# A change to a kernel

A Trainium2 kernel in Tile for eight cores. Each change is traced through the code before it is run; then its result is given, and at the end why.

## The inputs

From the reference program:

~~~python
kernel_name = 'mk_prb_d1_jaxref_r8_21286a'
~~~

The reference program's inputs, by name, type and shape, before any split over the cores:

~~~text
L0_attn_x: bfloat16 [4, 1024, 128]
L0_attn_Wqkv: bfloat16 [128, 384]
L0_attn_Wproj: bfloat16 [128, 128]
L0_ffn_Wg: bfloat16 [128, 512]
L0_ffn_bg: bfloat16 [512]
L0_ffn_Wu: bfloat16 [128, 512]
L0_ffn_bu: bfloat16 [512]
L0_ffn_Wd: bfloat16 [512, 128]
L0_ffn_bd: bfloat16 [128]
L0_ffn_Wq: bfloat16 [128, 512]
L0_ffn_keys: bfloat16 [4, 64, 2, 64]
L0_ffn_down_embed: bfloat16 [512, 128]
L0_ffn_up_embed: bfloat16 [512, 128]
~~~

## The kernel

This version passes the check below. Lines that stand in the diff are not repeated here, as marked.

~~~python
import numpy as np
import ml_dtypes
import concourse.bass as bass
import concourse.tile as tile
from concourse import mybir
BF = mybir.dt.bfloat16
F32 = mybir.dt.float32
I32 = mybir.dt.int32
ALU = mybir.AluOpType
ACTF = mybir.ActivationFunctionType
AX = mybir.AxisListType
ET = mybir.EngineType
NH, DH, C = 16, 8, 128
T = 1024
NKT = 8
SCALE = 1.0 / float(np.sqrt(8.0))
LIMIT = 75.0 * float(np.sqrt(8.0))
def input_shard_spec():
    return {"L0_attn_x": (("core_a", "core_b"), None, None)}
# ... lines 20 to 26 stand in the diff
    sin = np.tile(np.repeat(np.sin(fr), 2, axis=0), (NH, 1))
    rope = np.stack([cos, sin], axis=1)
    par = np.repeat(np.array([[0.0], [1.0]], np.float32), NH, axis=1)
    return con.astype(bf), rope.astype(bf), par.astype(bf)
def kernel(tc: tile.TileContext, ins: dict, outs: list) -> None:
    nc = tc.nc
    out = outs[0]
    con_np, rope_np, par_np = _tables()
    con_d = nc.inline_tensor(con_np, name="c_con")
    rope_d = nc.inline_tensor(rope_np, name="c_rope")
    par_d = nc.inline_tensor(par_np, name="c_par")
    eng = {ET.PE, ET.Activation, ET.DVE, ET.Pool, ET.SP}
    with (
        tc.sbuf_pool(name="const", bufs=1) as cp,
# ... lines 41 to 58 stand in the diff
        nc.sync.dma_start(out=down[:], in_=ins["L0_ffn_down_embed"].rearrange("(p a) d -> p a d", a=4))
        wq = cp.tile([128, 512], BF, name="wq")
        nc.sync.dma_start(out=wq[:], in_=ins["L0_ffn_Wq"][:, :])
        rope = cp.tile([128, 2, T], BF, name="rope")
        nc.sync.dma_start(out=rope[:], in_=rope_d[:])
        keys = cp.tile([128, 2, 128], BF, name="keys")
        nc.sync.dma_start(out=keys[:], in_=ins["L0_ffn_keys"].rearrange("h k p n -> (h k) (p n)").rearrange("(a r) f -> r a f", a=2))
        wg = cp.tile([128, 512], BF, name="wg")
        nc.sync.dma_start(out=wg[:], in_=ins["L0_ffn_Wg"][:, :])
        bgu = cp.tile([128, 8], BF, name="bgu")
        nc.sync.dma_start(out=bgu[:, 0:4], in_=ins["L0_ffn_bg"].rearrange("(p a) -> p a", a=4))
        nc.sync.dma_start(out=bgu[:, 4:8], in_=ins["L0_ffn_bu"].rearrange("(p a) -> p a", a=4))
        wu = cp.tile([128, 512], BF, name="wu")
        nc.sync.dma_start(out=wu[:], in_=ins["L0_ffn_Wu"][:, :])
        wd = cp.tile([128, 4, 128], BF, name="wd")
        nc.sync.dma_start(out=wd[:], in_=ins["L0_ffn_Wd"].rearrange("(p a) d -> p a d", a=4))
        up = cp.tile([128, 4, 128], BF, name="up")
        nc.sync.dma_start(out=up[:], in_=ins["L0_ffn_up_embed"].rearrange("(p a) d -> p a d", a=4))
        par_sp = nc.sync.partition_id() % 2
        par_act = nc.scalar.partition_id() % 2
        par_dve = nc.vector.partition_id() % 2
        parow = cp.tile([1, NH], BF, name="parow")
        nc.sync.dma_start(out=parow[:], in_=par_d[bass.ds(par_sp, 1)])
        xo = cp.tile([128, 4, C], BF, name="xo")
        xov = ins["L0_attn_x"][0].rearrange("(g p two) c -> two p g c", two=2, p=128)
        nc.sync.dma_start(out=xo[:], in_=xov[bass.ds(par_sp, 1)].rearrange("o p g c -> (o p) g c"))
        wproj = cp.tile([128, 128], BF, name="wproj")
        nc.sync.dma_start(out=wproj[:], in_=ins["L0_attn_Wproj"][:, :])
        bd = cp.tile([128, 128], BF, name="bd")
        nc.sync.dma_start(out=bd[:], in_=ins["L0_ffn_bd"][:].unsqueeze(0).to_broadcast([128, 128]))
        eps = cp.tile([128, 1], F32, name="eps")
        nc.vector.memset(eps[:], 1e-5)
        wz = cp.tile([128, 512], BF, name="wz")
        nc.vector.memset(wz[:], 0.0)
        xnT = cp.tile([128, T + 8], BF, name="xnT")
        nc.gpsimd.memset(xnT[:, 0:1], 0.0)
# ... lines 95 to 113 stand in the diff
        keysT = cp.tile([128, 256], BF, name="keysT")
        wqs = cp.tile([128, 4, 128], BF, name="wqs")
        wqk = cp.tile([128, 512], BF, name="wqk")
        bcol = cp.tile([128, 8], F32, name="bcol")
        def stats(hf):
            ks = slice(hf * 4, hf * 4 + 4)
            for kt in range(hf * 4, hf * 4 + 4):
# ... lines 121 to 170 stand in the diff
        q1 = wp.tile([128, 512], BF, name="q1")
        q2 = wp.tile([128, 512], BF, name="q2")
        qr = cp.tile([128, 512], BF, name="qr")
# ... lines 174 to 180 stand in the diff
        pus = {}
        def do_ht(c):
            ph = msp.tile([128, 512], F32, name="ph", tag="ms")
            nc.tensor.matmul(ph[:], lhsT=downT[:, c, :], rhs=xoT, start=True, stop=True)
            nc.scalar.activation(out=se[:, c, :], in_=ph[:], func=ACTF.Silu)
        def do_g(c):
            pg = msp.tile([128, 512], F32, name="pg", tag="ms")
            nc.tensor.matmul(pg[:], lhsT=wg4[:, c, :], rhs=xoT, start=True, stop=True)
            sg = cp.tile([128, 512], BF, name=f"sg{c}")
            nc.scalar.activation(out=sg[:], in_=pg[:], func=ACTF.Silu, bias=bcol[:, c : c + 1])
            sgs[c] = sg
        def do_u(c):
            pu = msp.tile([128, 512], F32, name="pu", tag="ms")
            nc.tensor.matmul(pu[:], lhsT=wu4[:, c, :], rhs=xoT, start=True, stop=True)
# ... lines 195 to 201 stand in the diff
            nc.tensor.matmul(kb, lhsT=wrot[:, 128:256], rhs=xnT[:, s], start=True, stop=True)
        def k_rope(hf, ka, kb):
            s = slice(hf * 512, hf * 512 + 512)
            nc.vector.tensor_tensor(out=k1[:, s], in0=ka, in1=rope[:, 0, s], op=ALU.mult)
            nc.vector.tensor_tensor(out=k2[:, s], in0=kb, in1=rope[:, 1, s], op=ALU.mult)
            nc.vector.tensor_tensor(out=kT[:, s], in0=k1[:, s], in1=k2[:, s], op=ALU.add)
        def v_mm(hf, pv):
            for j in range(4):
                kt = hf * 4 + j
                nc.tensor.matmul(pv[:, j, :, :].rearrange("p h d -> p (h d)"), lhsT=xnT[:, kt * 128 : kt * 128 + 128], rhs=wqkv[:, 256:384], start=True, stop=True)
        def v_ev(hf, pv):
            nc.vector.tensor_copy(out=vaug[:, hf * 4 : hf * 4 + 4, :, 0:8], in_=pv[:])
        do_ht(0)
# ... lines 215 to 248 stand in the diff
                ps = slice(p * 64, p * 64 + 64)
                for h in range(4):
                    nc.tensor.matmul(pq[:, h * 64 : h * 64 + 64], lhsT=wqT[ps, h, :], rhs=keysT[ps, h * 64 : h * 64 + 64], start=True, stop=True)
                nc.vector.tensor_copy(out=wqk[:, p * 256 : p * 256 + 256], in_=pq[:])
        xb = cp.tile([128, 4, C], F32, name="xb")
        def do_xb():
            nc.gpsimd.tensor_tensor(out=xb[:], in0=xo[:], in1=bd[:].unsqueeze(1).to_broadcast([128, 4, 128]), op=ALU.add)
        ffn = cp.tile([128, 4, C], F32, name="ffn")
        S = [dict() for _ in range(4)]
        def xo_g(g):
            return xnT[:, g * 256 : g * 256 + 256].rearrange("c (i two) -> c i two", two=2)[:, :, 1]
        def e0(g):
            d = S[g]
            sim = msp.tile([128, 8, 64], F32, name="sim", tag="ms")
            nc.tensor.matmul(sim[:].rearrange("p a b -> p (a b)"), lhsT=xo_g(g), rhs=wqk[:], start=True, stop=True)
# ... lines 264 to 283 stand in the diff
            p8 = wp.tile([128, 4, 8], F32, name="p8")
            for h in range(4):
                nc.vector.max(out=p8[:, h, :], in_=d["pr"][:, h, :, :].rearrange("p a b -> p (a b)"))
            d["p8"] = p8
        def e2c(g):
            d = S[g]
            z = wp.tile([128, 4], F32, name="z")
            nc.vector.tensor_reduce(out=z[:], in_=d["p8"][:], axis=AX.X, op=ALU.add)
            d["z"] = z
        def e2d(g):
            d = S[g]
            rz = wp.tile([128, 4], F32, name="rz")
            nc.vector.reciprocal(out=rz[:], in_=d["z"][:])
            d["rz"] = rz
# ... lines 298 to 304 stand in the diff
            d["E"] = wp.tile([128, 4, 8, 64], F32, name="E")
            d["W"] = wp.tile([128, 4, 512], BF, name="W")
# ... lines 307 to 313 stand in the diff
            nc.vector.scalar_tensor_tensor(out=d["W"][:, h, :], in0=e2_, scalar=d["thr"][:, h : h + 1], in1=e2_, op0=ALU.is_ge, op1=ALU.mult, accum_out=d["ws"][:, h : h + 1])
# ... lines 315 to 334 stand in the diff
            tsl = slice(g * 128, g * 128 + 128)
            po = msp.tile([128, 128], F32, name="po", tag="ms")
            for c in range(4):
                nc.tensor.matmul(po[:], lhsT=act[:, c, tsl], rhs=wd[:, c, :], start=(c == 0), stop=False)
            for c in range(4):
                nc.tensor.matmul(po[:], lhsT=d["A"][:, c, :], rhs=up[:, c, :], start=False, stop=(c == 3))
            d["po"] = po
        def e6a(g):
            nc.vector.tensor_tensor(out=ffn[:, g, :], in0=S[g]["po"][:], in1=xb[:, g, :], op=ALU.add)
        ysl = cp.tile([128, 4, NH, DH], BF, name="ysl")
        flag = cp.tile([128, 1], I32, name="flag")
        G = {}
        def gd_pool():
            nc.gpsimd.memset(ysl[:], 0.0)
        def gd0():
            mqk = cp.tile([128, 2], F32, name="mqk")
            nc.vector.tensor_reduce(out=mqk[:, 0:1], in_=qr[:], axis=AX.X, op=ALU.max, apply_absolute_value=True)
            G["mqk"] = mqk
        def gd1():
            nc.vector.tensor_reduce(out=G["mqk"][:, 1:2], in_=kT[:], axis=AX.X, op=ALU.max, apply_absolute_value=True)
        def gd2():
            bnd = cp.tile([128, 128], BF, name="bnd")
            nc.vector.tensor_tensor(out=bnd[:], in0=G["mqk"][:, 0:1].to_broadcast([128, 128]), in1=G["mqk"][:, 1:2].to_broadcast([128, 128]), op=ALU.mult)
            pbn = msp.tile([128, NH], F32, name="pbn", tag="ms")
            nc.tensor.matmul(pbn[:], lhsT=bnd[:], rhs=hm, start=True, stop=True)
            bmx = cp.tile([128, 1], F32, name="bmx")
            nc.vector.tensor_reduce(out=bmx[:], in_=pbn[:], axis=AX.X, op=ALU.max)
            nc.vector.tensor_scalar(out=flag[:], in0=bmx[:], scalar1=LIMIT, scalar2=None, op0=ALU.is_gt)
        def gd_if():
            rv = nc.values_load(flag[0:1, 0:1], engines=[ET.PE, ET.Activation, ET.DVE, ET.Pool, ET.SP], min_val=0, max_val=1)
            with tc.If(rv > 0):
                cm = cp.tile([128, 256], BF, name="cm")
                nc.gpsimd.memset(cm[:], 0.0)
                nc.gpsimd.affine_select(out=cm[:], in_=cm[:], pattern=[[-1, 256]], compare_op=ALU.is_ge, fill=-1e30, base=1, channel_multiplier=2)
                pad = cp.tile([1, NH], BF, name="pad")
                nc.gpsimd.tensor_scalar(out=pad[:], in0=parow[:], scalar1=1e30, scalar2=-1e30, op0=ALU.mult, op1=ALU.add)
                on1 = cp.tile([1, 128], BF, name="on1")
# ... lines 372 to 378 stand in the diff
                        rm = wp.tile([128, 2], F32, name="rm")
                        sls = []
                        for i, (a, w) in enumerate(halves):
                            sl = msp.tile([128, 512], F32, name="sl", tag="ms")
                            last = a + w == n
                            nc.tensor.matmul(sl[:, 0:w], lhsT=qh[:, g, :], rhs=kT[:, a : a + w], start=True, stop=False, skip_group_check=True)
                            if last:
                                nc.tensor.matmul(sl[:, w - 256 : w], lhsT=ident, rhs=cm[:], start=False, stop=(a > 0), skip_group_check=True)
                            if a == 0:
                                nc.tensor.matmul(sl[:, 0:1], lhsT=on1[:], rhs=pad[:, 0:1], start=False, stop=True, skip_group_check=True)
                            nc.vector.tensor_reduce(out=rm[:, i : i + 1], in_=sl[:, 0:w], axis=AX.X, op=ALU.max)
                            sls.append(sl)
                        nm = wp.tile([128, 1], F32, name="nm")
                        nc.vector.tensor_reduce(out=nm[:], in_=rm[:, 0 : len(halves)], axis=AX.X, op=ALU.max)
                        nc.vector.tensor_scalar(out=nm[:], in0=nm[:], scalar1=-SCALE, scalar2=None, op0=ALU.mult)
                        pe = wp.tile([128, 1024], BF, name="pe")
                        for sl, (a, w) in zip(sls, halves):
                            nc.scalar.activation(out=pe[:, a : a + w], in_=sl[:, 0:w], func=ACTF.Exp, scale=SCALE, bias=nm[:])
                        pT = msp.tile([128, 8, 128], BF, name="pT", tag="ms")
                        for kt in range(2 * g + 2):
                            nc.tensor.transpose(out=pT[:, kt, :], in_=pe[:, kt * 128 : kt * 128 + 128], identity=ident)
                        pS = wp.tile([128, 8, 128], BF, name="pS")
                        nc.scalar.copy(out=pS[:, 0 : 2 * g + 2, :], in_=pT[:, 0 : 2 * g + 2, :])
                        py = msp.tile([128, 9], F32, name="py", tag="ms")
                        for kt in range(2 * g + 2):
                            nc.tensor.matmul(py[:], lhsT=pS[:, kt, :], rhs=vaug[:, kt, bass.ds(h, 1), :].rearrange("p o e -> p (o e)"), start=(kt == 0), stop=(kt == 2 * g + 1))
                        ry = wp.tile([128, 1], F32, name="ry")
                        nc.vector.reciprocal(out=ry[:], in_=py[:, 8:9])
                        nc.vector.tensor_scalar(out=ysl[:, g, bass.ds(h, 1), :].rearrange("p o e -> p (o e)"), in0=py[:, 0:8], scalar1=ry[:], scalar2=None, op0=ALU.mult)
        chunks = []
        for g in range(4):
            for kt in [2 * g, 2 * g + 1] + list(range(2 * g)):
                if kt == 2 * g + 1:
                    chunks.append((g, kt, 0, 16, 64))
                else:
                    chunks.append((g, kt, 0, 8, 0))
                    chunks.append((g, kt, 8, 16, 0))
        NCH = len(chunks)
        first_of = {}
        last_of = {}
        for n, ch in enumerate(chunks):
            first_of.setdefault(ch[0], n)
            last_of[ch[0]] = n
        scs, Ps, yas = {}, {}, {}
# ... lines 423 to 432 stand in the diff
            if q0 == 0:
# ... lines 434 to 440 stand in the diff
            Ps[n] = P
# ... lines 442 to 459 stand in the diff
            nc.vector.copy_predicated(out=yn, mask=flag[:].to_broadcast([128, 128]), data=ysl[:, g].rearrange("p h d -> p (h d)"))
            pyT = msp.tile([128, 128], BF, name="pyT", tag="ms")
            nc.tensor.transpose(out=pyT[:], in_=yn, identity=ident)
            yT = wp.tile([128, 128], BF, name="yT")
            nc.vector.tensor_copy(out=yT[:], in_=pyT[:])
            tl[g] = yT
        def t2(g):
            pf = msp.tile([128, 128], F32, name="pf", tag="ms")
            nc.tensor.matmul(pf[:], lhsT=tl[g][:], rhs=wproj[:], start=True, stop=True)
            res = cp.tile([128, C], BF, name=f"res{g}")
            nc.vector.tensor_tensor(out=res[:], in0=pf[:], in1=ffn[:, g, :], op=ALU.add)
            tl[g] = res
        ov = out.rearrange("b (g p par) c -> g p b (par c)", p=128, par=2)
        def send(g):
            every = cp.tile([128, 8, C], BF, name=f"every{g}")
            with tc.collective(replica_groups=[list(range(8))], shared_outs=[every[:]], sems=1) as cc:
                (recv,) = cc.sems
                inc = cc.remote_dma_broadcast_einops(every[:], tl[g][:], remote_sem=recv, repeat="R p f -> S p R f")
                cc.wait_inc(recv, inc, acquire=[every[:]])
            nc.sync.dma_start(out=ov[g], in_=every[:].rearrange("p (b par) c -> p b (par c)", par=2))
# ... lines 480 to 587 stand in the diff
        at(33, e5a, 3)
        at(34, e6, 3)
        at(34, e6a, 3)
        def lag(n):
            g, kt, lo, hi, q0 = chunks[n]
            return 3 if kt >= 2 * g else 0
        pend = []
        score(0)
        score(1)
        for n in range(NCH):
            expo(n)
            if n + 2 < NCH:
                score(n + 2)
            for f, a in fill.get(n - 0.5, []):
                f(*a)
            pend.append((n + lag(n), n))
            for item in sorted(pend):
                if item[0] <= n:
                    pvm(item[1])
                    pend.remove(item)
            for f, a in fill.get(n, []):
                f(*a)
        for item in sorted(pend):
            pvm(item[1])
        t0(3)
        t1(3)
        t2(3)
        send(3)
~~~

## The check

Each version is built for the chip and then run in the instruction-level simulator with its race detector on. The run must end, and the outputs must be finite and agree with the reference within bounds. A version can fail by a data race, a semaphore race, a deadlock, NaN or inf, wrong values, a read of memory that it has not written, or a refusal by the build. The simulator fills memory that was never written with NaN and refuses most reads of bytes that still belong to an earlier tile. Tile gives a tile its slot at its first write; tiles of one tag take their slots in the order in which the code first writes them, while other ready work may be reordered; a deadlock over slots is found when the kernel is built.

## Change 1, to the kernel above

~~~diff
--- before.py
+++ after.py
@@ -20,7 +20,8 @@
 def _tables():
     bf = ml_dtypes.bfloat16
     hm = (np.arange(128)[:, None] // DH == np.arange(NH)[None, :]).astype(np.float32)
-    con = np.concatenate([np.eye(128, dtype=np.float32), hm], axis=1)
+    hm8 = (np.arange(128)[:, None] % 64 // DH == np.arange(8)[None, :]).astype(np.float32)
+    con = np.concatenate([np.eye(128, dtype=np.float32), hm, hm8], axis=1)
     inv = 1.0 / 10000.0 ** (np.arange(0, DH, 2, dtype=np.float32) / DH)
     fr = np.arange(T, dtype=np.float32)[None, :] * inv[:, None]
     cos = np.tile(np.repeat(np.cos(fr), 2, axis=0), (NH, 1))
@@ -41,18 +42,19 @@
         tc.sbuf_pool(name="work", bufs=2) as wp,
         tc.sbuf_pool(name="pp", bufs=8) as ppool,
         tc.psum_pool(name="sc", bufs=2) as scp,
-        tc.psum_pool(name="ya", bufs=1) as yap,
-        tc.psum_pool(name="ms", bufs=3) as msp,
+        tc.psum_pool(name="ya", bufs=2) as yap,
+        tc.psum_pool(name="ms", bufs=2) as msp,
         tc.manual_schedule(engines=eng),
     ):
         x_sb = cp.tile([128, NKT, C], BF, name="x_sb")
         xv = ins["L0_attn_x"][0].rearrange("(p kt) c -> p kt c", kt=NKT)
         nc.sync.dma_start(out=x_sb[:, 0:4, :], in_=xv[:, 0:4, :])
         nc.scalar.dma_start(out=x_sb[:, 4:8, :], in_=xv[:, 4:8, :])
-        con = cp.tile([128, 128 + NH], BF, name="con")
+        con = cp.tile([128, 136 + NH], BF, name="con")
         nc.sync.dma_start(out=con[:], in_=con_d[:])
         ident = con[:, 0:128]
         hm = con[:, 128 : 128 + NH]
+        hm8 = con[:, 128 + NH : 136 + NH]
         wqkv = cp.tile([128, 384], BF, name="wqkv")
         nc.sync.dma_start(out=wqkv[:], in_=ins["L0_attn_Wqkv"][:, :])
         down = cp.tile([128, 4, 128], BF, name="down")
@@ -95,19 +97,18 @@
         vaug = cp.tile([128, NKT, NH, 9], BF, name="vaug")
         nc.gpsimd.memset(vaug[:, :, :, 8:9], 1.0)
         pz = [cp.tile([128, NH, 128], BF, name=f"pz{i}") for i in range(2)]
-        nc.gpsimd.memset(pz[0][:, :, 0:64], 0.0)
         wrot = cp.tile([128, 256], BF, name="wrot")
-        hmx = cp.tile([128, NH, 128], BF, name="hmx")
+        hmx = cp.tile([128, 8, 128], BF, name="hmx")
         dact = cp.tile([128, 1], F32, name="dact")
-        nc.scalar.activation(out=dact[:], in_=eps[:], func=ACTF.Sqrt)
+        nc.scalar.activation(out=dact[:], in_=eps[:], func=ACTF.Silu)
         dummy = scp.tile([128, 512], F32, name="dummy", tag="sc")
         def heat(n):
             for _ in range(n):
                 nc.tensor.matmul(dummy[:], lhsT=wz[:, 0:128], rhs=wz[:], start=True, stop=True)
         st = cp.tile([128, NKT, 6], F32, name="st")
         mv = cp.tile([128, NKT, 2], F32, name="mv")
-        sd = cp.tile([128, NKT], F32, name="sd")
         rstd = cp.tile([128, NKT], F32, name="rstd")
+        nmr = cp.tile([128, NKT], F32, name="nmr")
         xn = cp.tile([128, NKT, C], BF, name="xn")
         downT = cp.tile([128, 4, 128], BF, name="downT")
         wqT = cp.tile([128, 4, 128], BF, name="wqT")
@@ -121,50 +122,62 @@
                 nc.vector.bn_stats(out=st[:, kt, :], in_=x_sb[:, kt, :])
             for kt in range(hf * 4, hf * 4 + 4):
                 nc.vector.bn_aggr(out=mv[:, kt, :], in_=st[:, kt, :])
-            nc.scalar.activation(out=sd[:, ks], in_=mv[:, ks, 1], func=ACTF.Sqrt, bias=eps[:])
+            nc.gpsimd.tensor_scalar(out=rstd[:, ks], in0=mv[:, ks, 1], scalar1=1e-5, scalar2=-0.5, op0=ALU.add, op1=ALU.pow)
+            if hf == 0:
+                nc.gpsimd.tensor_tensor(out=nmr[:, ks], in0=mv[:, ks, 0], in1=rstd[:, ks], op=ALU.mult)
+                nc.gpsimd.tensor_scalar(out=nmr[:, ks], in0=nmr[:, ks], scalar1=-1.0, scalar2=None, op0=ALU.mult)
         def norm(kt, e):
             e.tensor_scalar(out=xn[:, kt, :], in0=x_sb[:, kt, :], scalar1=mv[:, kt, 0:1], scalar2=rstd[:, kt : kt + 1], op0=ALU.subtract, op1=ALU.mult)
-        heat(9)
-        stats(0)
-        pd = msp.tile([128, 4, 128], BF, name="pd", tag="ms")
-        for c in range(4):
-            nc.tensor.transpose(out=pd[:, c, :], in_=down[:, c, :], identity=ident)
-        heat(3)
-        nc.scalar.copy(out=downT[:], in_=pd[:])
+        def norm_act(kt):
+            nc.scalar.activation(out=xn[:, kt, :], in_=x_sb[:, kt, :], func=ACTF.Identity, scale=rstd[:, kt : kt + 1], bias=nmr[:, kt : kt + 1])
+        heat(5)
         wv2 = wqkv[:, 0:256].rearrange("p (i two) -> p i two", two=2)
         wr2 = wrot[:].rearrange("p (i two) -> p i two", two=2)
         nc.gpsimd.tensor_scalar(out=wr2[:, :, 0], in0=wv2[:, :, 1], scalar1=-1.0, scalar2=None, op0=ALU.mult)
         nc.gpsimd.tensor_copy(out=wr2[:, :, 1], in_=wv2[:, :, 0])
+        stats(0)
+        nc.gpsimd.tensor_copy(out=wqs[:].rearrange("d h (p n) -> d p h n", p=2), in_=wq[:].rearrange("d (p h n) -> d p h n", p=2, h=4))
         stats(1)
-        nc.vector.reciprocal(out=rstd[:, 0:4], in_=sd[:, 0:4])
-        norm(3, nc.gpsimd)
-        norm(0, nc.vector)
-        norm(1, nc.vector)
-        nc.vector.reciprocal(out=rstd[:, 4:8], in_=sd[:, 4:8])
+        pd = msp.tile([128, 4, 128], BF, name="pd", tag="ms")
+        for c in range(4):
+            nc.tensor.transpose(out=pd[:, c, :], in_=down[:, c, :], identity=ident)
+        nc.scalar.copy(out=downT[:], in_=pd[:])
+        norm_act(0)
+        norm_act(1)
+        norm(2, nc.vector)
+        norm(3, nc.vector)
         norm(7, nc.gpsimd)
-        norm(2, nc.vector)
         norm(4, nc.vector)
         norm(5, nc.vector)
         norm(6, nc.vector)
-        nc.scalar.activation(out=dact[:], in_=eps[:], func=ACTF.Silu)
-        pts = [msp.tile([128, 4, 128], BF, name="pt", tag="ms") for _ in range(2)]
-        heat(4)
-        for kt in (0, 1):
+        heat(2)
+        pw = scp.tile([128, 4, 128], BF, name="pw", tag="sc")
+        for h in range(4):
+            nc.tensor.transpose(out=pw[:, h, :], in_=wqs[:, h, :], identity=ident)
+        nc.scalar.copy(out=wqT[:], in_=pw[:])
+        pts = [yap.tile([128, 4, 128], BF, name="pt", tag="ya") for _ in range(2)]
+        heat(1)
+        for kt in (2, 0, 3, 1):
             nc.tensor.transpose(out=pts[0][:, kt, :], in_=xn[:, kt, :], identity=ident)
-        heat(2)
-        for kt in (2, 3, 4, 5, 6, 7):
-            nc.tensor.transpose(out=pts[kt // 4][:, kt % 4, :], in_=xn[:, kt, :], identity=ident)
-        for hf, pr_ in enumerate((par_dve, par_act)):
+        heat(1)
+        for kt in (4, 5, 6, 7):
+            nc.tensor.transpose(out=pts[1][:, kt % 4, :], in_=xn[:, kt, :], identity=ident)
+        pk = msp.tile([128, 2, 128], BF, name="pk", tag="ms")
+        for a in range(2):
+            nc.tensor.transpose(out=pk[:, a, :], in_=keys[:, a, :], identity=ident)
+        for hf, pr_ in enumerate((par_act, par_dve)):
             ov_ = xnT[:, bass.ds(hf * 4 + 1 - pr_, 1024)].rearrange("c (p k) -> c k p", k=8)[:, 0:4, :]
-            if hf == 0:
-                nc.vector.tensor_copy(out=ov_, in_=pts[0][:])
+            if hf == 1:
+                nc.vector.tensor_copy(out=ov_, in_=pts[1][:])
             else:
-                nc.scalar.copy(out=ov_, in_=pts[1][:])
+                nc.scalar.copy(out=ov_, in_=pts[0][:])
+        nc.scalar.copy(out=keysT[:], in_=pk[:].rearrange("p a b -> p (a b)"))
         xoT = xnT[:, 0:T].rearrange("c (i two) -> c i two", two=2)[:, :, 1]
         nc.gpsimd.tensor_copy(out=bcol[:], in_=bgu[:])
-        nc.gpsimd.tensor_copy(out=wqs[:].rearrange("d h (p n) -> d p h n", p=2), in_=wq[:].rearrange("d (p h n) -> d p h n", p=2, h=4))
-        nc.gpsimd.tensor_copy(out=hmx[:], in_=hm.unsqueeze(2).to_broadcast([128, NH, 128]))
+        nc.gpsimd.tensor_copy(out=hmx[:], in_=hm8.unsqueeze(2).to_broadcast([128, 8, 128]))
         nc.gpsimd.tensor_copy(out=vaug[0:1, 0, :, 8], in_=parow[:])
+        for z_ in pz:
+            nc.gpsimd.memset(z_[:, :, 0:64], 0.0)
         act = cp.tile([128, 4, 512], BF, name="act")
         se = cp.tile([128, 4, 512], BF, name="se")
         rq = rope[:].rearrange("c s (i two) -> c s i two", two=2)
@@ -174,7 +187,7 @@
         k1 = wp.tile([128, 1024], BF, name="k1")
         k2 = wp.tile([128, 1024], BF, name="k2")
         kT = cp.tile([128, T], BF, name="kT")
-        qz = cp.tile([128, NH, 512], BF, name="qz")
+        qz = cp.tile([128, 8, 512], BF, name="qz")
         wg4 = wg[:].rearrange("d (m a) -> d a m", a=4)
         wu4 = wu[:].rearrange("d (m a) -> d a m", a=4)
         sgs = {}
@@ -195,7 +208,7 @@
             nc.vector.scalar_tensor_tensor(out=act[:, c, :], in0=pu[:], scalar=bcol[:, 4 + c : 5 + c], in1=sgs[c][:], op0=ALU.add, op1=ALU.mult)
         def do_qz(g, e):
             s = slice(g * 128, g * 128 + 128)
-            e.tensor_tensor(out=qz[:, :, s], in0=qr[:, s].unsqueeze(1).to_broadcast([128, NH, 128]), in1=hmx[:], op=ALU.mult)
+            e.tensor_tensor(out=qz[:, :, s], in0=qr[:, s].unsqueeze(1).to_broadcast([128, 8, 128]), in1=hmx[:], op=ALU.mult)
         def k_mm(hf, ka, kb):
             s = slice(hf * 512, hf * 512 + 512)
             nc.tensor.matmul(ka, lhsT=wqkv[:, 128:256], rhs=xnT[:, s], start=True, stop=True)
@@ -215,34 +228,29 @@
         qab = scp.tile([128, 1024], F32, name="qab", tag="sc")
         nc.tensor.matmul(qab[:, 0:512], lhsT=wqkv[:, 0:128], rhs=xoT, start=True, stop=True)
         nc.tensor.matmul(qab[:, 512:1024], lhsT=wrot[:, 0:128], rhs=xoT, start=True, stop=True)
-        do_ht(1)
         kab = scp.tile([128, 1024], F32, name="kab", tag="sc")
         k_mm(0, kab[:, 0:512], kab[:, 512:1024])
-        do_ht(2)
+        do_ht(1)
         nc.vector.tensor_tensor(out=q1[:], in0=qab[:, 0:512], in1=rq[:, 0, :, 1], op=ALU.mult)
         nc.vector.tensor_tensor(out=q2[:], in0=qab[:, 512:1024], in1=rq[:, 1, :, 1], op=ALU.mult)
+        do_ht(2)
         nc.vector.tensor_tensor(out=qr[:], in0=q1[:], in1=q2[:], op=ALU.add)
+        do_ht(3)
+        do_qz(0, nc.vector)
+        k_rope(0, kab[:, 0:512], kab[:, 512:1024])
         pv0 = yap.tile([128, 4, NH, DH], F32, name="pv0", tag="ya")
         v_mm(0, pv0)
-        do_ht(3)
-        k_rope(0, kab[:, 0:512], kab[:, 512:1024])
+        pv1 = yap.tile([128, 4, NH, DH], F32, name="pv1", tag="ya")
+        v_mm(1, pv1)
         for c in range(4):
             do_g(c)
-        do_qz(0, nc.vector)
-        do_qz(2, nc.gpsimd)
-        nc.gpsimd.memset(pz[1][:, :, 0:64], 0.0)
+        kab1 = scp.tile([128, 1024], F32, name="kab1", tag="sc")
+        k_mm(1, kab1[:, 0:512], kab1[:, 512:1024])
         nc.scalar.activation(out=dact[:], in_=eps[:], func=ACTF.Exp)
         do_qz(1, nc.vector)
+        k_rope(1, kab1[:, 0:512], kab1[:, 512:1024])
         v_ev(0, pv0)
-        do_qz(3, nc.gpsimd)
-        pw = msp.tile([128, 4, 128], BF, name="pw", tag="ms")
-        for h in range(4):
-            nc.tensor.transpose(out=pw[:, h, :], in_=wqs[:, h, :], identity=ident)
-        nc.vector.tensor_copy(out=wqT[:], in_=pw[:])
-        pk = msp.tile([128, 2, 128], BF, name="pk", tag="ms")
-        for a in range(2):
-            nc.tensor.transpose(out=pk[:, a, :], in_=keys[:, a, :], identity=ident)
-        nc.vector.tensor_copy(out=keysT[:], in_=pk[:].rearrange("p a b -> p (a b)"))
+        v_ev(1, pv1)
         def router():
             for p in range(2):
                 pq = msp.tile([128, 256], F32, name="pq", tag="ms")
@@ -264,20 +272,23 @@
             mx = wp.tile([128, 8, 8], F32, name="mx")
             for i in range(8):
                 nc.vector.max(out=mx[:, i, :], in_=sim[:, i, :])
-            cen = wp.tile([128, 8, 72], F32, name="cen")
-            nc.vector.tensor_tensor(out=cen[:, :, 0:64], in0=sim[:], in1=mx[:, :, 0:1].to_broadcast([128, 8, 64]), op=ALU.subtract)
-            nc.vector.tensor_tensor(out=cen[:, :, 64:72], in0=mx[:], in1=mx[:, :, 0:1].to_broadcast([128, 8, 8]), op=ALU.subtract)
+            cen = wp.tile([128, 352], F32, name="cen")
+            mxb = mx[:, :, 0:1]
+            nc.vector.tensor_tensor(out=cen[:, 0:256].rearrange("p (h k) -> p h k", h=4), in0=sim[:, 4:8, :], in1=mxb[:, 4:8].to_broadcast([128, 4, 64]), op=ALU.subtract)
+            nc.vector.tensor_tensor(out=cen[:, 256:288].rearrange("p (h k) -> p h k", h=4), in0=sim[:, 0:4, 0:8], in1=mxb[:, 0:4].to_broadcast([128, 4, 8]), op=ALU.subtract)
+            nc.vector.tensor_tensor(out=cen[:, 288:352].rearrange("p (h k) -> p h k", h=8), in0=mx[:], in1=mxb.to_broadcast([128, 8, 8]), op=ALU.subtract)
             d["cen"] = cen
         def e1(g):
             d = S[g]
-            ex = wp.tile([128, 8, 72], F32, name="ex")
+            ex = wp.tile([128, 352], F32, name="ex")
             nc.scalar.activation(out=ex[:], in_=d["cen"][:], func=ACTF.Exp)
-            d["ex"] = ex
+            d["ey"] = ex[:, 0:256].rearrange("p (h k) -> p h k", h=4)
+            d["e8"] = ex[:, 256:288].rearrange("p (h k) -> p h k", h=4)
+            d["et"] = ex[:, 288:352].rearrange("p (h k) -> p h k", h=8)
         def e2a(g):
             d = S[g]
-            ex = d["ex"]
             pr = wp.tile([128, 4, 8, 8], F32, name="pr")
-            nc.vector.tensor_tensor(out=pr[:], in0=ex[:, 0:4, 64:72].unsqueeze(3).to_broadcast([128, 4, 8, 8]), in1=ex[:, 4:8, 64:72].unsqueeze(2).to_broadcast([128, 4, 8, 8]), op=ALU.mult)
+            nc.gpsimd.tensor_tensor(out=pr[:], in0=d["et"][:, 0:4, :].unsqueeze(3).to_broadcast([128, 4, 8, 8]), in1=d["et"][:, 4:8, :].unsqueeze(2).to_broadcast([128, 4, 8, 8]), op=ALU.mult)
             d["pr"] = pr
         def e2b(g):
             d = S[g]
@@ -298,7 +309,7 @@
         def e2e(g):
             d = S[g]
             exn = wp.tile([128, 4, 8], F32, name="exn")
-            nc.vector.tensor_tensor(out=exn[:], in0=d["ex"][:, 0:4, 0:8], in1=d["rz"][:].unsqueeze(2).to_broadcast([128, 4, 8]), op=ALU.mult)
+            nc.gpsimd.tensor_tensor(out=exn[:], in0=d["e8"], in1=d["rz"][:].unsqueeze(2).to_broadcast([128, 4, 8]), op=ALU.mult)
             thr = wp.tile([128, 4], F32, name="thr")
             nc.vector.scalar_tensor_tensor(out=thr[:], in0=d["p8"][:, :, 7], scalar=1.0 - 2.0**-20, in1=d["rz"][:], op0=ALU.mult, op1=ALU.mult)
             d["thr"], d["exn"] = thr, exn
@@ -307,7 +318,7 @@
             d["ws"] = wp.tile([128, 4], F32, name="ws")
         def e3(g, h):
             d = S[g]
-            nc.gpsimd.tensor_tensor(out=d["E"][:, h], in0=d["ex"][:, 4 + h, 0:64].unsqueeze(1).to_broadcast([128, 8, 64]), in1=d["exn"][:, h, :].unsqueeze(2).to_broadcast([128, 8, 64]), op=ALU.mult)
+            nc.gpsimd.tensor_tensor(out=d["E"][:, h], in0=d["ey"][:, h, :].unsqueeze(1).to_broadcast([128, 8, 64]), in1=d["exn"][:, h, :].unsqueeze(2).to_broadcast([128, 8, 64]), op=ALU.mult)
         def e4(g, h):
             d = S[g]
             e2_ = d["E"][:, h].rearrange("p a b -> p (a b)")
@@ -315,20 +326,24 @@
         def e4r(g):
             d = S[g]
             wt = wp.tile([128, 4], F32, name="wt")
-            nc.vector.tensor_scalar(out=wt[:], in0=d["ws"][:], scalar1=-1.0, scalar2=1.0, op0=ALU.mult, op1=ALU.add)
-            nc.vector.tensor_tensor(out=d["W"][:, :, 511], in0=d["W"][:, :, 511], in1=wt[:], op=ALU.add)
+            nc.gpsimd.tensor_scalar(out=wt[:], in0=d["ws"][:], scalar1=-1.0, scalar2=1.0, op0=ALU.mult, op1=ALU.add)
+            nc.gpsimd.tensor_tensor(out=d["W"][:, :, 511], in0=d["W"][:, :, 511], in1=wt[:], op=ALU.add)
         def e5(g):
             d = S[g]
-            gT = msp.tile([128, 4, 128], F32, name="gT", tag="ms")
             W4 = d["W"][:].rearrange("p h (m a) -> p h a m", a=4)
+            gT = [msp.tile([128, 4, 64], F32, name="gT", tag="ms") for _ in range(2)]
             for c in range(4):
                 for h in range(4):
-                    nc.tensor.matmul(gT[:, c, :], lhsT=W4[:, h, c, :], rhs=ident, start=(h == 0), stop=(h == 3))
+                    for r in range(2):
+                        rs_ = slice(r * 64, r * 64 + 64)
+                        nc.tensor.matmul(gT[r][:, c, :], lhsT=W4[rs_, h, c, :], rhs=con[rs_, r * 64 : r * 64 + 64], start=(h == 0), stop=(h == 3))
             d["gT"] = gT
         def e5a(g):
             d = S[g]
             A = wp.tile([128, 4, 128], BF, name="A")
-            nc.vector.tensor_tensor(out=A[:], in0=d["gT"][:], in1=se[:, :, g * 128 : g * 128 + 128], op=ALU.mult)
+            for r in range(2):
+                o = g * 128 + r * 64
+                nc.vector.tensor_tensor(out=A[:, :, r * 64 : r * 64 + 64], in0=d["gT"][r][:], in1=se[:, :, o : o + 64], op=ALU.mult)
             d["A"] = A
         def e6(g):
             d = S[g]
@@ -372,7 +387,7 @@
                 nc.gpsimd.memset(on1[:], 1.0)
                 with tc.For_i(0, NH, 1) as h:
                     qh = wp.tile([128, 4, 128], BF, name="qh")
-                    nc.vector.tensor_tensor(out=qh[:], in0=qr[:].rearrange("c (g q) -> c g q", g=4), in1=hmx[:, bass.ds(h, 1), :].to_broadcast([128, 4, 128]), op=ALU.mult)
+                    nc.vector.tensor_tensor(out=qh[:], in0=qr[:].rearrange("c (g q) -> c g q", g=4), in1=con[:, bass.ds(h + 128, 1)].unsqueeze(2).to_broadcast([128, 4, 128]), op=ALU.mult)
                     for g in range(4):
                         n = 256 * (g + 1)
                         halves = [(a, min(512, n - a)) for a in range(0, n, 512)]
@@ -423,10 +438,12 @@
         def score(n):
             g, kt, lo, hi, q0 = chunks[n]
             w = 128 - q0
-            sc = scp.tile([128, hi - lo, w], F32, name="sc", tag="sc")
-            step = 512 // w
-            for a in range(lo, hi, step):
-                nc.tensor.matmul(sc[:, a - lo : a - lo + step, :], lhsT=kT[:, kt * 128 : kt * 128 + 128], rhs=qz[:, a : a + step, g * 128 + q0 : g * 128 + 128], start=True, stop=True)
+            nm = (hi - lo) // 2
+            m0 = lo // 2
+            sc = scp.tile([128, 2, nm, w], F32, name="sc", tag="sc")
+            for r in range(2):
+                rs_ = slice(r * 64, r * 64 + 64)
+                nc.tensor.matmul(sc[:, r], lhsT=kT[rs_, kt * 128 : kt * 128 + 128], rhs=qz[rs_, m0 : m0 + nm, g * 128 + q0 : g * 128 + 128], start=True, stop=True)
             scs[n] = sc
         def expo(n):
             g, kt, lo, hi, q0 = chunks[n]
@@ -434,7 +451,7 @@
                 P = ppool.tile([128, 8, 128], BF, name="P")
             else:
                 P = pz[g % 2]
-            nc.scalar.activation(out=P[:, :, q0:], in_=scs.pop(n)[:], func=ACTF.Exp, scale=SCALE)
+            nc.scalar.activation(out=P[:, :, q0:], in_=scs.pop(n)[:].rearrange("p r m q -> p (r m) q"), func=ACTF.Exp, scale=SCALE)
             if kt >= 2 * g:
                 pm = P[:, :, q0 : q0 + 64]
                 nc.gpsimd.affine_select(out=pm, in_=pm, pattern=[[0, hi - lo], [2, 64]], compare_op=ALU.is_ge, fill=0.0, base=1, channel_multiplier=-1)
@@ -442,18 +459,26 @@
         def pvm(n):
             g, kt, lo, hi, q0 = chunks[n]
             if n == first_of[g]:
-                yas[g] = yap.tile([128, NH, 9], F32, name="ya", tag="ya")
+                yas[g] = [yap.tile([128, NH, 9], F32, name="ya", tag="ya") for _ in range(2)]
             ya = yas[g]
             P = Ps.pop(n)
-            for h in range(lo, hi):
-                nc.tensor.matmul(ya[:, h, :], lhsT=P[:, h - lo, :], rhs=vaug[:, kt, h, :], start=(n == first_of[g] and h == lo), stop=(n >= last_of[g] - 1), skip_group_check=True)
+            nm = (hi - lo) // 2
+            first = n == first_of[g]
+            for j in range(hi - lo):
+                h = 8 * (j // nm) + lo // 2 + j % nm
+                for r in range(2):
+                    rs_ = slice(r * 64, r * 64 + 64)
+                    nc.tensor.matmul(ya[r][:, h, :], lhsT=P[rs_, j, :], rhs=vaug[rs_, kt, h, :], start=(first and j == 0), stop=(n >= last_of[g] - 1), skip_group_check=True)
         tl = {}
         def t0(g):
-            ya = yas[g]
+            yl = wp.tile([128, NH, 9], F32, name="yl")
+            nc.vector.tensor_copy(out=yl[:], in_=yas[g][0][:])
+            ys = wp.tile([128, NH, 9], F32, name="ys")
+            nc.vector.tensor_tensor(out=ys[:], in0=yas[g][1][:], in1=yl[:], op=ALU.add)
             rs = wp.tile([128, NH], F32, name="rs")
-            nc.vector.reciprocal(out=rs[:], in_=ya[:, :, 8])
+            nc.vector.reciprocal(out=rs[:], in_=ys[:, :, 8])
             yn = cp.tile([128, NH, DH], BF, name=f"yn{g}")
-            nc.vector.tensor_tensor(out=yn[:], in0=ya[:, :, 0:8], in1=rs[:].unsqueeze(2).to_broadcast([128, NH, DH]), op=ALU.mult)
+            nc.vector.tensor_tensor(out=yn[:], in0=ys[:, :, 0:8], in1=rs[:].unsqueeze(2).to_broadcast([128, NH, DH]), op=ALU.mult)
             tl[g] = yn
         def t1(g):
             yn = tl[g][:].rearrange("p h d -> p (h d)")
@@ -480,108 +505,87 @@
         fill = {}
         def at(n, f, *a):
             fill.setdefault(n, []).append((f, a))
-        def k1_mm():
-            G["ka"] = msp.tile([128, 512], F32, name="ka1", tag="ms")
-            G["kb"] = msp.tile([128, 512], F32, name="kb1", tag="ms")
-            k_mm(1, G["ka"][:], G["kb"][:])
-        def k1_rope():
-            k_rope(1, G["ka"][:], G["kb"][:])
-        def v1():
-            pv1 = msp.tile([128, 4, NH, DH], F32, name="pv1", tag="ms")
-            v_mm(1, pv1)
-            v_ev(1, pv1)
+        def chain(n, g):
+            at(n, e2c, g)
+            at(n, e2d, g)
+            at(n, e2e, g)
+            for h in range(4):
+                at(n, e3, g, h)
         at(0, router)
-        at(0, k1_mm)
-        at(0, k1_rope)
-        at(2, e0, 0)
-        at(3, v1)
-        at(4, e1, 0)
-        at(4, do_u, 0)
-        at(4, do_xb)
-        at(4, gd_pool)
-        at(5, e2a, 0)
-        at(5, do_u, 1)
+        at(0, do_u, 0)
+        at(1, e0, 0)
+        at(3, e1, 0)
+        at(3, do_u, 1)
+        at(3, do_xb)
+        at(4, e2a, 0)
+        at(4, do_u, 2)
+        at(5, do_qz, 2, nc.vector)
         at(5, e2b, 0)
         at(5.5, t0, 0)
-        at(6, e2c, 0)
-        at(6, do_u, 2)
-        at(6, e2d, 0)
-        at(6, gd0)
-        at(7, gd1)
-        at(6, e2e, 0)
-        at(7, do_u, 3)
-        for h in range(4):
-            at(7, e3, 0, h)
+        at(6, do_u, 3)
+        chain(6, 0)
+        at(7, gd_pool)
         at(8, e0, 1)
-        at(9, gd2)
+        at(9, gd0)
+        at(9, e4, 0, 0)
+        at(10, t0, 1)
         at(10, e1, 1)
-        at(10, e4, 0, 0)
         at(10, e4, 0, 1)
         at(11, e2a, 1)
         at(11, e4, 0, 2)
-        at(11, e2b, 1)
+        at(12, e2b, 1)
         at(12, e4, 0, 3)
-        at(12, e2c, 1)
         at(12, e4r, 0)
-        at(12, e2d, 1)
-        at(12.5, t0, 1)
-        at(13, e2e, 1)
-        at(13, gd_if)
-        for h in range(4):
-            at(13, e3, 1, h)
-        at(13, e0, 2)
-        at(14, e5, 0)
-        at(15, e5a, 0)
-        at(15, e1, 2)
-        at(16, t1, 0)
-        at(16, e2a, 2)
+        chain(13, 1)
+        at(13, gd1)
+        at(13, e5, 0)
+        at(14, e5a, 0)
+        at(14, gd2)
+        at(15, e0, 2)
+        at(16, gd_if)
         at(16, e6, 0)
-        at(16, e4, 1, 0)
-        at(17, e2b, 2)
+        at(17, e1, 2)
+        at(17, t1, 0)
         at(17, e6a, 0)
-        at(17, e4, 1, 1)
-        at(17, e2c, 2)
-        at(18, e4, 1, 2)
-        at(18, e2d, 2)
-        at(18, e4, 1, 3)
-        at(18, e2e, 2)
-        for h in range(4):
-            at(18, e3, 2, h)
-        at(19, e4r, 1)
+        at(17, e4, 1, 0)
+        at(18, e2a, 2)
+        at(18, do_qz, 3, nc.vector)
+        at(18, e4, 1, 1)
         at(19, t2, 0)
-        at(19, e0, 3)
+        at(19, e2b, 2)
+        at(19, e4, 1, 2)
         at(20, send, 0)
+        at(20, e4, 1, 3)
+        at(20, e4r, 1)
+        chain(20, 2)
         at(21, e5, 1)
-        at(21, e1, 3)
-        at(22, e5a, 1)
-        at(22, e2a, 3)
+        at(21, e5a, 1)
+        at(22, e0, 3)
         at(23, t1, 1)
-        at(23, e2b, 3)
         at(23, e6, 1)
+        at(23, e6a, 1)
         at(23.5, t0, 2)
+        at(24, e1, 3)
         at(24, e4, 2, 0)
-        at(24, e2c, 3)
-        at(24, e6a, 1)
-        at(24, e2d, 3)
-        at(24, e4, 2, 1)
-        at(24, e2e, 3)
-        for h in range(4):
-            at(25, e3, 3, h)
+        at(25, e2a, 3)
+        at(25, e4, 2, 1)
         at(25, t2, 1)
-        at(25, e4, 2, 2)
-        at(26, send, 1)
-        at(26, e4, 2, 3)
-        at(26, e4r, 2)
-        at(27, t1, 2)
+        at(26, e2b, 3)
+        at(26, e4, 2, 2)
+        at(27, send, 1)
+        at(27, e4, 2, 3)
+        at(27, e4r, 2)
+        chain(27, 3)
         at(28, e5, 2)
-        at(28, e5a, 2)
-        at(29, e6, 2)
-        at(29, e6a, 2)
+        at(28, t1, 2)
+        at(29, e5a, 2)
         at(29, e4, 3, 0)
+        at(30, e6, 2)
+        at(30, e6a, 2)
         at(30, e4, 3, 1)
-        at(30, t2, 2)
+        at(31, t2, 2)
         at(31, e4, 3, 2)
-        at(31, send, 2)
+        at(32, send, 2)
         at(32, e4, 3, 3)
         at(32, e4r, 3)
         at(33, e5, 3)
~~~

### Trace

1. Hunks in order.
- `_tables`: adds `hm8`, so `con` has 152 columns.
- Pools: `ya` goes from 1 to 2 buffers, `ms` from 3 to 2; `con` tile is widened.
- Setup: `hmx` and `qz` hold 8 head slots; the `pz` memsets move; `sd` is dropped and `nmr` added.
- Stats and norm: the square root moves to Pool as add/pow; `norm_act` is new; `pw` uses tag `sc`, `pts` use `ya`, `pk` uses `ms`.
- Q/K/V: `kab1` on `sc`, `pv1` on `ya`, both before the loop.
- Router: `cen` and `ex` become flat [128, 352]; several small operations move to Pool; `gT` becomes two `ms` tiles.
- Rare path: the mask comes from `con[:, bass.ds(h + 128, 1)]`.
- Attention: scores and PV split over two 64-row halves; `ya` is a pair.
- Schedule: the `at` table is rewritten.

2. PSUM space. The largest `sc` tile is [128, 1024] fp32, 4 KiB, two banks; two buffers take 4 banks. `ya` tiles are at most `pv0`, 4·16·8·4 = 2048 bytes, one bank each, so 2. `ms` takes 2. The total is 8 of 8 banks; it fits.

3. Early `sc` slots. `dummy` takes slot 0, `pw` slot 1. The last `heat(1)` and `nc.scalar.copy(out=wqT[:], in_=pw[:])` both precede `qab` and `kab`, which take the two slots. `kab1` waits for the DVE reads of `qab` into `q1` and `q2`, which come earlier in the code than anything waiting on `kab1`. No cycle here.

4. Norm operands. Does any activation read an `nmr` column not written? `nmr` is filled for `hf == 0`, columns 0 to 3; `norm_act` runs for 0 and 1 only. `rstd` is written by Pool for both halves before any norm. Pool touches SBUF only in these lines, which agrees with the Trainium skill's statement in "PSUM — Partial Sum Buffer" that GpSimd has no PSUM access. Closed.

5. Head order. `hm8` marks `p % 64 // 8 == m`, so row half r and slot m mean head 8r + m. For `lo=0, hi=8`: nm = 4, m0 = 0, and `sc[:, r, m]` holds heads 0–3 and 8–11. In `pvm`, `h = 8 * (j // nm) + lo // 2 + j % nm` gives 0–3 for j 0–3 and 8–11 for j 4–7. For `lo=8`: 4–7 and 12–15. For the 16-head chunk nm = 8, giving 0–15. These agree.

6. Row tiles and banks. Do the two halves write one bank at once? `sc[:, 0]` and `sc[:, 1]` are 512 fp32 each, separate banks; `ya[0]`, `ya[1]` and `gT[0]`, `gT[1]` are separate tiles. The accumulation start for `ya` falls on j == 0 once per tile, and later columns find cleared bits and overwrite. In `gT[r]` each c finishes its four h before the next c starts. Sound.

7. `ya` slots. Chunks per group are 3, 7, 11, 15, so first indices are 0, 3, 10, 21. Diagonal chunks lag by 3: group 0 ends at n=5, `t0` runs at 5.5, and `pvm(3)` comes at 6. Group 1 ends at 9, `t0(1)` is at 10, `pvm(10)` at 13. Group 2 ends at 20, `t0(2)` is at 23.5, `pvm(21)` at 24. Both slots are released before the next pair is needed.

8. Data before use. `do_qz(2)` at 5 precedes score(10), issued at n=8; `do_qz(3)` at 18 precedes score(21), issued at n=19. `flag` is written by `gd2` at 14 and read by `gd_if` at 16, then by `t1(0)` at 17. `ysl` is cleared at 7. Covered.

9. `ms` slots with only two buffers. Each `e5` takes both: `gT = [msp.tile(...) for _ in range(2)]`. They are released only after the two reads in `e5a`. Any new `ms` tile between them must wait for `e5a`.
- g=0: `e5` is last at 13; `e5a` is first at 14, before `gd2` takes `pbn`. Fine.
- g=1: `at(21, e5, 1)` then `at(21, e5a, 1)`. Fine.
- g=3: both at 33, `e6` at 34. Fine.
- g=2: `at(28, e5, 2)`, `at(28, t1, 2)`, `at(29, e5a, 2)`. Here `t1(2)` falls between.

10. Follow g=2. After `e5(2)`, `gT[0]` and `gT[1]` hold both slots. `t1(2)` makes `pyT = msp.tile([128, 128], BF, name="pyT", tag="ms")`, first written by `nc.tensor.transpose(out=pyT[:], in_=yn, identity=ident)`. That write needs the slot of `gT[0]`, hence completion of the r=0 multiply in `e5a(2)` on DVE. But DVE has earlier in program order `nc.vector.tensor_copy(out=yT[:], in_=pyT[:])`, which waits for that transpose. Could DVE run `e5a(2)` first? All five engines are listed in `tc.manual_schedule(engines=eng)`, so each queue is taken to keep the written order. "PSUM — Partial Sum Buffer" in the Trainium skill also states that VectorE's queue is strict FIFO. The cycle is: transpose waits for `e5a`, `e5a` stands behind the `yT` copy, the copy waits for the transpose.

11. Did the removed table have this? It had `t1(2)` at 27, then `e5` and `e5a` both at 28, with one `gT` tile and three buffers. The move to 28, the second `gT` tile and the smaller pool together make the cycle.

12. Remaining `ms` users. `e6(0)` holds `po` from 16 to `e6a` at 17, with `pyT` of `t1(0)` in the second slot. `sl`, `sl`, `pT` in the rare path: `pT` needs only the exponentials, issued before it. Neither closes a cycle.

13. Forecast. The numeric and memory steps hold. One fault stands, between `e5(2)` and `e5a(2)`, on every run in the written order; the build's slot search should find it as a deadlock. The remaining doubt is whether the builder moves `e5a` ahead of the `yT` copy despite the manual schedule.

Verdict before the run: it deadlocks (chance of passing: 10 in 100).

### Result

The version was refused by the build.

~~~text
AssertionError: tensor_scalar on nc.gpsimd: op0=add and op1=pow must each be one of bypass, add, subtract, mult, max, min, is_equal, is_gt, is_ge, is_le, is_lt, the Pool engine's TENSOR_SCALAR op set (neuron-cc: NCC_IXCG966 "Instruction engine check failed (Pool)"; a bit-vector op pair is a Vector-engine-only form there, NCC_IBIR766). not_equal and the bit-vector ops run on nc.vector.tensor_scalar; divide, pow, mod and abs_max on neither engine's tensor_scalar
~~~

## Trying a fix

The message refuses op1=pow with op0=add on nc.gpsimd's tensor_scalar and adds that pow is on neither engine's tensor_scalar. The only such call is the new line in `stats` that writes `rstd` with `scalar1=1e-5, scalar2=-0.5`. Moving it to nc.vector would therefore not help. The change deleted `sd`, the ScalarE Sqrt and both reciprocals for it. A repair must supply 1/sqrt(var + 1e-5) in `rstd` before `nmr` and the norms: Sqrt with `bias=eps[:]` into `sd`, then VectorE's reciprocal, inside `stats`. The other printed gpsimd tensor_scalar calls use mult or add. Separately, steps 9 to 11 hold: `e5(2)` fills both `ms` slots, so `t1(2)` waits for the later `e5a(2)`. Placing `t1(2)` before `e5(2)` breaks that cycle.

~~~diff
--- before.py
+++ after.py
@@ -108,4 +108,5 @@
         st = cp.tile([128, NKT, 6], F32, name="st")
         mv = cp.tile([128, NKT, 2], F32, name="mv")
+        sd = cp.tile([128, NKT], F32, name="sd")
         rstd = cp.tile([128, NKT], F32, name="rstd")
         nmr = cp.tile([128, NKT], F32, name="nmr")
@@ -123,5 +124,6 @@
             for kt in range(hf * 4, hf * 4 + 4):
                 nc.vector.bn_aggr(out=mv[:, kt, :], in_=st[:, kt, :])
-            nc.gpsimd.tensor_scalar(out=rstd[:, ks], in0=mv[:, ks, 1], scalar1=1e-5, scalar2=-0.5, op0=ALU.add, op1=ALU.pow)
+            nc.scalar.activation(out=sd[:, ks], in_=mv[:, ks, 1], func=ACTF.Sqrt, bias=eps[:])
+            nc.vector.reciprocal(out=rstd[:, ks], in_=sd[:, ks])
             if hf == 0:
                 nc.gpsimd.tensor_tensor(out=nmr[:, ks], in0=mv[:, ks, 0], in1=rstd[:, ks], op=ALU.mult)
@@ -577,6 +579,6 @@
         at(27, e4r, 2)
         chain(27, 3)
+        at(28, t1, 2)
         at(28, e5, 2)
-        at(28, t1, 2)
         at(29, e5a, 2)
         at(29, e4, 3, 0)
~~~

Sqrt and reciprocal are the forms that passed before, and each wait points to earlier work: DVE statistics, ScalarE, DVE, then Pool for `nmr`. The added `sd` costs 32 bytes per partition. With `t1(2)` first, `pyT` is freed by the `yT` copy, and both `gT` tiles live only until `e5a(2)`. The other `ms` users close no cycle. The risk left is another build rule behind the first refusal, or a slot cycle among the rewritten setup lines. Chance of passing: 77 in 100.

The patched version passed the check.

The run confirms that the build takes the patched `stats`. It does not test the swap of `t1(2)` and `e5(2)` alone, and nothing ran on a chip. The patch cures the refusal. It gives up the square root on Pool: VectorE's first reciprocal waits for ScalarE and now stands before `stats(1)`, while the kernel before the change had both reciprocals after `stats(1)`. "The other printed gpsimd tensor_scalar calls use mult or add" is incomplete: `norm(7, nc.gpsimd)` uses `op0=ALU.subtract`, also a listed op.

## Why change 1 failed

The rule that decides the case comes from the builder's message: Pool's `tensor_scalar` takes only a fixed set of ops, and a power is outside it. Each op of the pair is judged alone, so the accepted first op does not help. Before the change these lines were protected because the root was a ScalarE activation and the inverse a VectorE reciprocal. The refusal comes while `stats(0)` is being traced, before slots are assigned.

On a chip. The build refuses this version, so no program exists and nothing reaches a chip.

The trace in hindsight. Step 4 went wrong. It tested only "Pool touches SBUF only in these lines" and which columns were written, then wrote "Closed". Whether Pool's `tensor_scalar` accepts `pow` was assumed. The line itself showed an op that no other printed Pool instruction uses, which was a reason to doubt it; the refusal itself rests on the builder's rule.

Steps 9 to 11 named a deadlock between `e5(2)`, `t1(2)` and `e5a(2)`. The build stopped earlier, so this was not run. The patched version does not have that order, since `at(28, t1, 2)` now precedes `at(28, e5, 2)`. Its pass agrees with the finding without proving it, because no run had the accepted arithmetic with the old order.

An illegal op met in `stats(0)` comes ahead of any slot search. So step 13's "One fault stands" was false, and the verdict foresaw a failure but named one that the build never reached. Step 12 holds: in the rare path `pT` comes after the exponentials of the `sl` tiles, and those free the slots.

To carry over. When a change moves arithmetic to Pool or brings in a new ALU op, check each `op0` and `op1` against what that engine's instruction form accepts: `pow` is refused in `tensor_scalar` on both engines, while a ScalarE `ACTF.Sqrt` followed by `nc.vector.reciprocal` builds and passes.
